# A change to a kernel

A Trainium2 kernel in raw Bass. Each change is traced through the code before it is run; then its result is given, and at the end why.

## The inputs

From the reference program:

~~~python
kernel_name = 'mk_lm_tower_d2_tok_ids1024_r4_a06ec1'
~~~

The reference program's inputs, by name, type and shape:

~~~text
x: int32 [8, 1024]
L0_tok_W: float32 [256, 8000]
L0_attn_Wqkv: float32 [16, 48]
L0_attn_bqkv: float32 [48]
L0_attn_Wr: float32 [256, 256]
L0_attn_br: float32 [256]
L0_ffn_gate_W: float32 [256, 4]
L0_ffn_gate_b: float32 [4]
L0_ffn_W1: float32 [4, 256, 256]
L0_ffn_b1: float32 [4, 256]
L0_ffn_g1: float32 [4, 256]
L0_ffn_be1: float32 [4, 256]
L0_ffn_W2: float32 [4, 256, 256]
L0_ffn_b2: float32 [4, 256]
L0_ffn_g2: float32 [4, 256]
L0_ffn_be2: float32 [4, 256]
L1_attn_x_kv: float32 [512, 1, 256]
L1_attn_to_q: float32 [64, 16, 256]
L1_attn_to_k: float32 [64, 16, 256]
L1_attn_to_v: float32 [64, 16, 256]
L1_attn_to_out: float32 [256, 64, 16]
L1_attn_for_pos_enc: float32 [64, 16, 256]
L1_ffn_w_gate: float32 [704, 256]
L1_ffn_w_up: float32 [704, 256]
L1_ffn_w_down: float32 [256, 704]
~~~

## The kernel

This version passes the check below. Parts that the changes do not touch are left out, as marked.

~~~python
from contextlib import ExitStack
import numpy as np
import concourse.bass as bass
from concourse import mybir
F32 = mybir.dt.float32
BF16 = mybir.dt.bfloat16
I32 = mybir.dt.int32
U32 = mybir.dt.uint32
ALU = mybir.AluOpType
ACT = mybir.ActivationFunctionType
AX = mybir.AxisListType
P = 128
B, S, D = 8, 1024, 256
VOCAB = 8000
TOKENS = B * S
TILES = TOKENS // P
TPB = S // P
HEADS, HE = 16, 16
HALVES = 2 * B
HPG = 4
EPS = 1e-5
# ... lines 22 to 30 stand in the diff
        u = 2 * (HPG * kt + hh)
        return [(u, P * kt, 512), (u + 1, 512, S)]
    return [(TPB * HPG + HPG * (kt - TPB // 2) + hh, P * kt, S)]
# ... lines 34 to 42 stand in the diff
        eng.wait_ge(waits[0][0], 1)
    for (sem, _), value in zip(waits, values):
        eng.wait_ge(sem, value)
AT = {
    0: {"LN_STATS": 1, "LN_NORM": 3, "XT": 6, "PV_COPY": 0, "TMP": 0, "PT": 5, "OT": 21, "WR": 22, "RSUM": 5, "SUF": 9, "QK": 8, "QK_STEP": 2, "MID_LAG": 2, "V": 12, "VG": 0, "LOAD": 11, "MX": 6, "MX_END": 29, "MX_CURVE": 1.2},
    1: {"PV_COPY": 0, "TMP": 0, "PT": 2, "WR": 1, "V": 8, "VG": 6, "LOAD": 6, "MX": 3, "MX_END": 28, "MX_CURVE": 1.2},
    "V_IN": 0, "WR_IN": 1,
# ... lines 50 to 56 stand in the diff
        others.setdefault(min(pos, 31), []).extend(events)
    if prologue:
# ... lines 59 to 77 left out
    if v:
        at(pos_of["V"], ("R", "V", "dve", 0), ("R", "V", "dve", 1))
# ... lines 80 to 94 stand in the diff
    events = []
    for pos in range(32 if scores else max(others, default=-1) + 1):
        if scores:
            kt, h = divmod(pos, HPG)
# ... lines 99 to 103 left out
def number(events, start):
    out, (u, dve, act) = [], start
    for e in events:
# ... lines 107 to 110 left out
        else:
            out.append(e)
    return out, (u, dve, act)
# ... lines 114 to 122 stand in the diff
    out, at = {}, (0, 0, 0)
    for name in ("init", "first", "loop", "last", "final"):
        out[name], end = number(sections[name], at)
        per = tuple(b - a for a, b in zip(at, end))
        out[name + "/per"] = per
        at = tuple(a + (HALVES - 2) * p for a, p in zip(at, per)) if name == "loop" else end
    assert out["loop/per"][0] % RING_BANKS == 0
    return out
def attention_one(nc, dram, h, shared):
    plans = plan()
    with ExitStack() as ctx:
        def sb(name, shape, dt=F32):
            return ctx.enter_context(nc.sbuf_tensor(name, shape, dt))
        def sem(name):
            return ctx.enter_context(nc.semaphore(name))
        w_qkv = sb("w_qkv", [P, 3, P])
        b_q = sb("b_q", [P, 2])
# ... lines 140 to 146 stand in the diff
        after = sb("after", [P, TPB])
# ... lines 148 to 154 left out
        parts = sb("parts", [P, 2, 3, S], BF16)
        Vh = sb("Vh", [P, TPB, P])
        Rsum = sb("Rsum", [P, TPB, P])
# ... lines 158 to 171 stand in the diff
        acc = sb("acc", [P, TPB, HPG, HE + 1])
        rden = sb("rden", [P, TPB, HPG])
# ... lines 174 to 176 left out
        ring = [ctx.enter_context(nc.psum_tensor(f"ring{i}", [P, 512], F32)) for i in range(RING_BANKS)]
        pv = ctx.enter_context(nc.psum_tensor("pv", [P, S], F32))
        minus_ok = sem("minus_ok")
        tok_in, w_in, const_ok, pool_c = sem("tok_in"), sem("w_in"), sem("const_ok"), sem("pool_c")
        gat0, gat1 = sem("gat0"), sem("gat1")
        filled, read_dve, read_act = sem("ring_filled"), sem("ring_read_dve"), sem("ring_read_act")
        mv_ok, rstd_ok, xn_ok = sem("mv_ok"), sem("rstd_ok"), sem("xn_ok")
# ... lines 184 to 195 stand in the diff
            eng.wait_ge(s, value)
# ... lines 197 to 204 left out
        def read_before(eng, section, num, how=lambda eng, w: wait(eng, *w)):
            first = [e for e in plans[section] if e[1] == "R" and e[3] == "dve"][0]
            how(eng, (read_dve, num(first[-1][1] - 1, 1)))
        def bank_free(pe, section, num, e):
            uses = [x for x in plans[section] if x[1] == "R"]
            k = uses.index(e)
            if k >= RING_BANKS:
                read(pe, section, num, uses[k - RING_BANKS])
            elif e[-1][0] >= RING_BANKS:
                first = [x for x in uses if x[3] == "dve"][0]
                wait(pe, read_dve, num(first[-1][1] - RING_BANKS + k, 1))
# ... lines 216 to 222 left out
        with nc.Block() as block:
            @block.sync
            def _(sp):
                sp.dma_start(tok[:], dram["tok"]).then_inc(tok_in, 16)
                sp.wait_ge(const_ok, 1)
                for i in range(8):
                    rows = slice(16 * i, 16 * i + 16)
                    sp.dma_start(w_qkv[rows, :, rows], dram["Wqkv"].rearrange("e (n f) -> e n f", n=3)).then_inc(w_in, 16)
                    sp.dma_start(b_q[rows, :], dram["bq"]).then_inc(w_in, 16)
# ... lines 232 to 258 stand in the diff
                    sp.dma_start(dst, src).then_inc(shared["ahead_in"], 16)
            @block.gpsimd
            def _(pool):
                k = [0]
                def link(ins):
                    k[0] += 1
                    ins.then_inc(pool_c, 1)
                    pool.wait_ge(pool_c, k[0])
                def triangle(t, keep, **kw):
                    link(nc.gpsimd.memset(t[:], 1.0))
                    link(nc.gpsimd.affine_select(out=t[:], in_=t[:], compare_op=keep, fill=0.0, **kw))
# ... lines 270 to 279 left out
                link(nc.gpsimd.memset(Vg[:, :, :, :, HE:HE + 1], 1.0))
                nc.gpsimd.memset(cand[:], 0.0).then_inc(const_ok, 1)
# ... lines 282 to 288 stand in the diff
                nc.gpsimd.tensor_copy(suf[:, :, :, HE], after[:, :, None].broadcast_to([P, TPB, 8])).then_inc(const_ok, 1)
                def run(section, hb, it):
                    num = numbers(section, it)
                    for e in plans[section]:
# ... lines 293 to 318 left out
                        elif kind == "RSUM":
                            read_before(pool, section, num, wait_apart)
                            for t in range(TPB - 2, -1, -1):
# ... lines 322 to 325 left out
                                if t:
                                    ins.then_inc(rsum_c, 1)
                                    pool.wait_ge(rsum_c, (TPB - 2) * hb + TPB - 1 - t)
# ... lines 329 to 342 stand in the diff
                            if gi:
                                read(pool, section, num, use(section, "SUF", 1))
# ... lines 345 to 364 left out
            def _(act):
                def run(section, hb, it):
                    num = numbers(section, it)
                    for e in plans[section]:
# ... lines 369 to 378 left out
                        elif kind == "R" and e[3] == "act":
                            act.wait_ge(filled, num(e[-1][0], 0) + 1)
                            src = ring[e[-1][0] % RING_BANKS]
                            if e[2] == "XT":
                                c = e[4]
                                nc.scalar.activation(xT[:, 512 * c:512 * c + 512], src[:], ACT.Copy).then_inc(read_act, 1)
                            elif e[2] == "QK":
                                w, c = e[4:6]
# ... lines 387 to 393 stand in the diff
                                                     bias=b_q[:, w:w + 1]).then_inc(read_act, 1)
                            elif e[2] == "OT":
                                c = e[4]
                                nc.scalar.activation(OT[:, 512 * c:512 * c + 512], src[:], ACT.Copy).then_inc(read_act, 1)
                        elif kind == "MID":
                            w, c = e[2:4]
                            act.wait_ge(rest_ok, 4 * (hb + 1) + 2 * w + c + 1)
                            nc.scalar.activation(parts[:, w, 1, 512 * c:512 * c + 512], f32part[:, c, :],
# ... lines 402 to 408 stand in the diff
                            act.wait_ge(pv_ok, 8 * g + 8)
# ... lines 410 to 415 left out
            def _(dve):
                nc.vector.memset(Ks[STACK:P, :, :, :], -1.0).then_inc(minus_ok, 1)
                dve.wait_ge(const_ok, 3)
                def run(section, hb, it):
                    num = numbers(section, it)
                    for e in plans[section]:
# ... lines 422 to 442 left out
                        elif kind == "VG":
# ... lines 444 to 448 left out
                            nc.vector.tensor_copy(Vg[:, nxt, :, :, 0:HE],
# ... lines 450 to 480 stand in the diff
                                j = e[4]
                                nc.vector.tensor_tensor(Vh[:, 4 * j:4 * j + 4, :], src[:].rearrange("p (t n) -> p t n", t=4),
                                                        b_v[:, None, :].broadcast_to([P, 4, P]), ALU.add).then_inc(read_dve, 1)
# ... lines 484 to 503 left out
            def _(pe):
# ... lines 505 to 507 left out
                def run(section, hb, it):
                    num = numbers(section, it)
                    for e in plans[section]:
                        gi, kind = e[0], e[1]
                        G = 2 * hb + gi
# ... lines 513 to 520 stand in the diff
                                                 Ks[0:ROWS, gi, hh, P * kt:P * kt + P],
                                                 Qs[0:ROWS, gi, hh, lo:hi], start=True, stop=True).then_inc(st_ok, 1)
                        elif kind == "PV":
# ... lines 524 to 531 left out
                            for lo, hi in ((P * kt, 512), (512, S)) if kt < 4 else ((P * kt, S),):
                                for hh in range(HPG):
                                    ins = nc.tensor.matmul(pv[32 * hh:32 * hh + 32, lo:hi], Vg[:, par, kt, hh, :],
# ... lines 535 to 540 stand in the diff
                            if e[2] == "XT":
# ... lines 542 to 552 left out
                            elif e[2] == "SUF":
                                read_before(pe, section, num)
                                pe.wait_ge(rsum_ok, hb + 1)
                                for t in range(4 * e[4], 4 * e[4] + 4):
                                    o = out[:, P * (t % 4):P * (t % 4) + P]
# ... lines 558 to 578 stand in the diff
                                    ins = nc.tensor.transpose(out[:, P * (t % 4):P * (t % 4) + P], pvS[:, P * t:P * t + P], ident[:])
                            elif e[2] == "OT":
# ... lines 581 to 591 left out
E4 = 4
KEYS = 8
PAIRS = HEADS // 2
# ... lines 595 to 609 left out
def prepare(nc, dram, w, wf, staged, staged_in):
    with ExitStack() as ctx:
        def sb(name, shape, dt=F32):
            return ctx.enter_context(nc.sbuf_tensor(name, shape, dt))
        def sem(name):
            return ctx.enter_context(nc.semaphore(name))
# ... lines 616 to 621 left out
        rows, left = sb("rows", [P, E4 * D // 64]), sb("left", [P, 2, E4 * D // 64])
# ... lines 623 to 629 left out
        ps = [ctx.enter_context(nc.psum_tensor(f"prep{i}", [P, 512], F32)) for i in range(4)]
        turn = [ctx.enter_context(nc.psum_tensor(f"turn{i}", [P, 512], F32)) for i in range(4)]
        kv_in, qo_in, loaded, rows_in, zeroed = sem("kv_in"), sem("qo_in"), sem("loaded"), sem("rows_in"), sem("zeroed")
# ... lines 633 to 638 stand in the diff
        for n in ("w_gate", "w_up"):
# ... lines 640 to 647 left out
        LOADS = [
            (w["W1"][:, 0], dram["W1"][:, 0:P, :].rearrange("e p n -> p e n")),
            (w["W1"][:, 1], dram["W1"][:, P:D, :].rearrange("e p n -> p e n")),
            (w["W2"][:, 0], dram["W2"][:, 0:P, :].rearrange("e p n -> p e n")),
# ... lines 652 to 658 stand in the diff
        ]
        with nc.Block() as block:
            @block.sync
            def _(sp):
                for n, b in enumerate(("b1", "b2")):
                    sp.dma_start(rows[64 * n:64 * n + 64, :], dram[b].rearrange("e (a b) -> (e a) b", b=E4 * D // 64)).then_inc(rows_in, 16)
                for dst, src in KV:
                    sp.dma_start(dst, src).then_inc(kv_in, 16)
                for dst, src in QO:
# ... lines 668 to 679 stand in the diff
                for n in ("w_gate", "w_up"):
# ... lines 681 to 683 left out
                act.dma_start(vals["w_down"][:].rearrange("p (c n) -> p c n", c=2),
                              dram["w_down"].rearrange("(c p) n -> p c n", p=P)).then_inc(w_in["w_down"], 16)
                for n in names:
# ... lines 687 to 692 stand in the diff
                nc.gpsimd.memset(w["minus_half4"][:], -0.5).then_inc(made, 1)
                nc.gpsimd.memset(w["ones_b"][:], 1.0).then_inc(made, 1)
# ... lines 695 to 721 left out
                    def link(ins, at):
                        ins.then_inc(step, 1)
                        dve.wait_ge(step, 6 * k + at)
# ... lines 725 to 818 left out
                            ins = nc.tensor.transpose(turn[b % 4][0:rows_, P * at:P * at + P], vals[n][:, lo:lo + rows_], w["ident"][:])
# ... lines 820 to 823 left out
def experts_and_attention_two(nc, dram, h, w):
# ... lines 825 to 831 left out
    with ExitStack() as ctx:
        def sb(name, shape, dt=F32):
            return ctx.enter_context(nc.sbuf_tensor(name, shape, dt))
        def two(name, shape, dt=F32):
            return [sb(f"{name}_{a}", shape, dt) for a in range(2)]
        def sem(name):
            return ctx.enter_context(nc.semaphore(name))
        def wait(eng, s, value):
            if isinstance(value, int) and value <= 0:
                return
            eng.wait_ge(s, value)
# ... lines 843 to 847 left out
        stB, mvB, rsB, rw, nmw = sb("stB", [P, E4, 6]), sb("mvB", [P, E4, 2]), sb("rsB", [P, E4]), sb("rw", [P, E4]), sb("nmw", [P, E4])
# ... lines 849 to 855 stand in the diff
# ... lines 856 to 860 left out
        sum_ps = ctx.enter_context(nc.psum_tensor("sum_ps", [P, 512], F32))
# ... lines 862 to 867 left out
# ... lines 868 to 873 stand in the diff
# ... lines 874 to 885 left out
        with nc.Block() as block:
            @block.tensor
            def _(pe):
                def run(i, par):
# ... lines 890 to 894 left out
                        nc.tensor.matmul(mm2[p][:], w["ones_b"][:], w["b2p"][:, 512 * p:512 * p + 512], start=True, stop=False)
# ... lines 896 to 909 left out
                                ins = nc.tensor.transpose(mmT[p][:, P * k:P * k + P], hN[:, e, P * c:P * c + P], w["ident"][:])
# ... lines 911 to 916 left out
                            nc.tensor.matmul(mm1[p][:], w["ones_b"][:], w["b1p"][:, 512 * p:512 * p + 512], start=True, stop=False)
# ... lines 918 to 921 left out
                    if on(i, 6) or on(i, 2):
                        wait(pe, be2_read, upto(i, 3))
                        wait(pe, out_read, upto(i, 7))
                        if on(i, 6):
                            pe.wait_ge(aw_ok, upto(i, 6))
# ... lines 927 to 933 stand in the diff
# ... lines 934 to 936 left out
                                ins = nc.tensor.transpose(in_ps[:, P * c:P * c + P], x2[other][:, P * c:P * c + P], w["ident"][:])
# ... lines 938 to 941 left out
                                ins = nc.tensor.transpose(in_ps[:, D + P * c:D + P * c + P], x3[:, P * c:P * c + P], w["ident"][:])
# ... lines 943 to 951 left out
                            nc.tensor.matmul(sum_ps[:, 0:D], wtT[:], w["be2"][:], start=True, stop=True).then_inc(be2_ok, 1)
# ... lines 953 to 968 left out
            def _(act):
                def run(i, par):
# ... lines 971 to 986 left out
                    if on(i, 6) or on(i, 2):
                        wait(act, awt_ok, upto(i, 6))
                        wait(act, wt4_ok, upto(i, 2))
# ... lines 990 to 996 stand in the diff
# ... lines 997 to 1014 left out
            def _(pool):
# ... lines 1016 to 1019 left out
                def run(i, par):
# ... lines 1021 to 1061 left out
                    if on(i, 5):
# ... lines 1063 to 1065 left out
                        nc.gpsimd.tensor_tensor(aw[:].rearrange("p (a b) -> p a b", a=HEADS), lx[:],
                                                lr[:, :, None].broadcast_to([P, HEADS, KEYS]), ALU.mult).then_inc(aw_ok, 1)
# ... lines 1068 to 1073 stand in the diff
                        dve.wait_ge(gate_c, 6 * i + at)
# ... lines 1075 to 1127 left out
                        nc.vector.tensor_tensor(ge[:], ge[:], w["before"][:], ALU.mult).then_inc(gate_c, 1)
# ... lines 1129 to 1154 left out
                    if on(i, 1):
# ... lines 1156 to 1162 stand in the diff
                        nc.vector.bn_aggr(mv3[:], st3[:]).then_inc(mv3_ok, 1)
# ... lines 1164 to 1199 left out
    HALF = INNER // 2
# ... lines 1201 to 1208 left out
        def sb(name, shape, dt=F32):
            return ctx.enter_context(nc.sbuf_tensor(name, shape, dt))
        def sem(name):
            return ctx.enter_context(nc.semaphore(name))
        def wait(eng, s, value):
            if isinstance(value, int) and value <= 0:
                return
            eng.wait_ge(s, value)
        def two(name, shape, dt=F32):
            return [sb(f"{name}_{a}", shape, dt) for a in range(2)]
# ... lines 1219 to 1232 left out
        st_ok, mv_ok, eps_ok, rs_ok, rsP_ok, x_ok, lift_ok = (sem("f_" + n) for n in ("st_ok", "mv_ok", "eps_ok", "rs_ok", "rsP_ok", "x_ok", "lift_ok"))
# ... lines 1234 to 1283 left out
                            nc.tensor.transpose(rest_ps[:, 0:P], src[:, 4 * P:5 * P], w["ident"][:])
                            ins = nc.tensor.transpose(rest_ps[0:LAST, 3 * P:4 * P], src[:, 5 * P:INNER], w["ident"][:])
                        if on(i, -1):
                            for c in range(2):
                                ins = nc.tensor.transpose(rest_ps[:, P * (1 + c):P * (2 + c)], src[:, INNER + P * c:INNER + P * c + P], w["ident"][:])
# ... lines 1289 to 1292 left out
                                ins = nc.tensor.transpose(four_ps[:, P * k:P * k + P], src[:, P * k:P * k + P], w["ident"][:])
# ... lines 1294 to 1423 left out
def build(nc, dram):
    with ExitStack() as ctx:
        def sb(name, shape, dt=F32):
            return ctx.enter_context(nc.sbuf_tensor(name, shape, dt))
        h = sb("h", [P, TILES, D])
        ident, ident_b = sb("ident", [P, P]), sb("ident_b", [P, P], BF16)
# ... lines 1430 to 1434 left out
        made = ctx.enter_context(nc.semaphore("ident_made"))
# ... lines 1436 to 1446 left out
        wf = {"ident": ident, "minus_half": minus_half, "w_gate": sb("q_w_gate", [P, 2, INNER]),
              "w_up": sb("q_w_up", [P, 2, INNER]), "down": sb("q_down", [P, CHUNKS, D])}
        with ExitStack() as inner:
# ... lines 1450 to 1458 stand in the diff
            experts_and_attention_two(nc, dram, h, w)
# ... lines 1460 to 1489 left out
    dram = {name: nc.dram_tensor(f"in_{name}", x.shape, mybir.dt.from_np(x.dtype), kind="ExternalInput").ap()
            for name, x in arrays.items()}
# ... lines 1492 to 1495 left out
~~~

## The check

Each version is built for the chip and then run in the instruction-level simulator with its race detector on. The run must end, and the outputs must be finite and agree with the reference within bounds. A version can fail by a data race, a semaphore race, a deadlock, NaN or inf, wrong values, a read of memory that it has not written, or a refusal by the build. The simulator fills memory that was never written with NaN and refuses most reads of bytes that still belong to an earlier tile.

## Change 1, to the kernel above

~~~diff
--- before.py
+++ after.py
@@ -22,9 +22,21 @@
 SOFT = 1.0 / float(np.sqrt(HE))
 STACK = 96
 ROWS = STACK + 2
-FULL_BANKS = [[(4, 0, 4)], [(7, 0, 4)], [(7, 4, 3), (1, 0, 1)], [(6, 0, 4)],
-              [(6, 4, 2), (2, 0, 2)], [(5, 0, 4)], [(5, 4, 1), (3, 0, 3)]]
-MAX_BANKS = len(FULL_BANKS) + 2
+PAIRS_MX = HPG // 2
+HALF = P // 2
+MAX_PLAN = [
+    ([(7, 0, 4)], None, (slice(7, 8), slice(0, 4))),
+    ([(7, 4, 4)], (3, 1), (slice(7, 8), slice(4, 8))),
+    ([(6, 0, 4)], None, (slice(6, 7), slice(0, 4))),
+    ([(5, 0, 4)], None, (slice(5, 6), slice(0, 4))),
+    ([(4, 0, 4)], None, (slice(4, 5), slice(0, 4))),
+    ([(3, 0, 4)], (3, 1), (slice(3, 4), slice(0, 4))),
+    ([(5, 4, 2), (6, 4, 2)], (1, 1), (slice(5, 7), slice(4, 6))),
+    ([(1, 0, 2), (2, 0, 2)], (1, 1), (slice(1, 3), slice(0, 2))),
+    ([(0, 0, 1), (2, 2, 1), (4, 4, 1), (6, 6, 1)], (0, 4), (slice(0, 8, 2), slice(7, 8))),
+]
+MAX_BANKS = len(MAX_PLAN)
+FUTURE = -2.0 ** 126
 SCORE_BANKS, RING_BANKS = 2, 4
 def score_units(kt, hh):
     if kt < TPB // 2:
@@ -34,9 +46,6 @@
 STAGE = 2 * HPG * S
 UNITS = TPB * HPG + TPB // 2 * HPG
 assert UNITS % SCORE_BANKS == 0
-def wait_each(eng, *waits):
-    for sem, value in waits:
-        eng.wait_ge(sem, value)
 def wait_apart(eng, *waits):
     values = [value if isinstance(value, int) else eng.to_reg(value) for _, value in waits]
     if not all(isinstance(value, int) for value in values):
@@ -50,7 +59,7 @@
 }
 ALONE = {"LN_STATS": 0, "LN_NORM": 1, "XT": 2, "QK": 8, "QK_STEP": 1, "MID_LAG": 1, "V": 12, "PV_COPY": 1, "TMP": 2, "PT": 5, "OT": 11,
          "WR": 14, "VG": 14, "LOAD": 14, "MX": 15, "MX_END": 31, "MX_CURVE": 1.0}
-def window(gi, ot, wr, tail, prologue, v, scores, following):
+def window(gi, ot, wr, tail, prologue, v, scores, following, load_max=False):
     others = {}
     pos_of = AT[gi] if scores else ALONE
     def at(pos, *events):
@@ -80,15 +89,18 @@
     if following:
         at(pos_of["VG"], ("VG",))
         at(pos_of["LOAD"], ("LOAD",))
+        if not scores:
+            at(pos_of["LOAD"], *(("LOAD_FIRST", p) for p in range(PAIRS_MX)))
         uses = []
-        for h in range(HPG):
+        for p in range(PAIRS_MX):
             for k in range(MAX_BANKS):
-                uses.append([("R", "MX", "dve", h, k)])
-                if h and k == 1:
-                    uses[-1].append(("MAX_FINAL", h - 1))
-                if h and k == 5:
-                    uses[-1].append(("R", "CT", "dve", h - 1))
-        uses.append([("MAX_FINAL", HPG - 1), ("R", "CT", "dve", HPG - 1), ("EQ",)])
+                uses.append([("R", "MX", "dve", 2 * p, k), ("R", "MX", "dve", 2 * p + 1, k)])
+                if p and k == 3:
+                    uses[-1] += [("R", "CT", "dve", p - 1)]
+                if p and k == 4 and load_max:
+                    uses[-1] += [("LOAD_MAX", p - 1)]
+            uses[-1] += [("MAX_FINAL", p)]
+        uses.append([("R", "CT", "dve", PAIRS_MX - 1), ("EQ",)] + ([("LOAD_MAX", PAIRS_MX - 1)] if load_max else []))
         lo, hi = pos_of["MX"], pos_of["MX_END"]
         for n, u in enumerate(uses):
             at(int(lo + (hi - lo) * (n / len(uses)) ** pos_of["MX_CURVE"]), *u)
@@ -114,9 +126,9 @@
 def plan():
     v1, wr1 = bool(AT["V_IN"]), bool(AT["WR_IN"])
     sections = {
-        "init": window(1, False, False, False, True, True, False, True),
-        "first": window(0, False, False, False, True, not v1, True, True) + window(1, False, False, True, False, v1, True, True),
-        "loop": window(0, True, not wr1, True, True, not v1, True, True) + window(1, False, wr1, True, False, v1, True, True),
+        "init": window(1, False, False, False, True, True, False, True, True),
+        "first": window(0, False, False, False, True, not v1, True, True, True) + window(1, False, False, True, False, v1, True, True, True),
+        "loop": window(0, True, not wr1, True, True, not v1, True, True, True) + window(1, False, wr1, True, False, v1, True, True, True),
         "last": window(0, True, not wr1, True, False, False, True, True) + window(1, False, wr1, True, False, False, True, False),
         "final": window(0, True, True, True, False, False, False, False),
     }
@@ -140,7 +152,8 @@
         b_v = sb("b_v", [P, P])
         w_r = sb("w_r", [P, 2, D])
         ident, ident_b = shared["ident"], shared["ident_b"]
-        lower = sb("lower", [P, P])
+        future = sb("future", [P, P], BF16)
+        ident2, future2 = sb("ident2", [P, 2, P], BF16), sb("future2", [P, 2, P], BF16)
         upper = sb("upper", [P, P])
         ones = sb("ones", [P, P])
         minus_half = sb("minus_half", [P, TPB])
@@ -158,14 +171,15 @@
         suf = sb("suf", [P, TPB, 8, HE + 1])
         Qs, Ks = (shared["stage"][:, STAGE * n // 2:STAGE * (n + 1) // 2].bitcast(BF16).rearrange("p (a h s) -> p a h s", a=2, h=HPG)
                   for n in range(2))
+        Qm, Km = sb("Qm", [P, PAIRS_MX, S], BF16), sb("Km", [P, PAIRS_MX, S], BF16)
         Vg = sb("Vg", [P, 2, TPB, HPG, 32])
         probs = sb("probs", [P, 8, S])
-        cand = sb("cand", [P, 2, TPB, 8])
+        cand = sb("cand", [P, 2, TPB, 9])
         count = sb("count", [P, TPB], I32)
         m32 = sb("m32", [P, 2, HPG, TPB])
         c12 = sb("c12", [P, 2, HPG, 2, TPB], BF16)
         cf = sb("cf", [P, 2, HPG, TPB])
-        ct = sb("ct", [16, 2, HPG, P], BF16)
+        ct = sb("ct", [32, 2, PAIRS_MX, P], BF16)
         eq = sb("eq", [P, 2, HPG, TPB])
         pvS = sb("pvS", [P, S])
         tmp = sb("tmp", [P, TPB, HPG, HE + 1])
@@ -184,12 +198,13 @@
         rest_ok, mid_ok, parts_ok = sem("rest_ok"), sem("mid_ok"), sem("parts_ok")
         stats_c, rs_c, rsum_c, rsum_ok = sem("stats_c"), sem("rs_c"), sem("rsum_c"), sem("rsum_ok")
         vg_ok = sem("vg_ok")
-        stack_in = [sem(f"stack_in{i}") for i in range(HPG)]
-        shift_in = [sem(f"shift_in{i}") for i in range(HPG)]
+        stack_in = [sem(f"stack_in{i}") for i in range(PAIRS_MX)]
+        shift_in = [sem(f"shift_in{i}") for i in range(PAIRS_MX)]
+        max_in = [sem(f"max_in{i}") for i in range(PAIRS_MX)]
         m_ok, cm_c, cm_ok, eq_ok = sem("m_ok"), sem("cm_c"), sem("cm_ok"), sem("eq_ok")
         st_ok, exp_ok, mask_ok, pv_ok, pvS_ok = sem("st_ok"), sem("exp_ok"), sem("mask_ok"), sem("pv_ok"), sem("pvS_ok")
         tmp_ok, rd_ok, o_ok = sem("tmp_ok"), sem("rd_ok"), sem("o_ok")
-        WEIGHTS = 8 * 2 + 2
+        WEIGHTS = 8 * 2 + 2 + 8
         def wait(eng, s, value):
             if isinstance(value, int) and value <= 0:
                 return
@@ -232,27 +247,48 @@
                 sp.dma_start(b_v[:].rearrange("p (a b) -> p a b", a=8),
                              dram["bqkv"][None, None, 32:48].broadcast_to([P, 8, 16])).then_inc(w_in, 16)
                 sp.dma_start(w_r[:], dram["Wr"].rearrange("(c p) n -> p c n", p=P)).then_inc(w_in, 16)
+                sp.wait_ge(const_ok, 3)
+                for j in range(2):
+                    for i in range(2):
+                        rows, half = slice(HALF * j, HALF * j + HALF), slice(HALF * i, HALF * i + HALF)
+                        sp.dma_start(ident2[rows, i, :], ident_b[half, :]).then_inc(w_in, 16)
+                        sp.dma_start(future2[rows, i, :], future[half, :]).then_inc(w_in, 16)
                 def run(section, hb, it):
                     num = numbers(section, it)
                     for e in plans[section]:
                         g, par = 2 * hb + e[0] + 1, (e[0] + 1) % 2
                         if e[1] == "LOAD":
-                            sp.wait_ge(parts_ok, 4 * (hb + 1 + e[0]))
-                            wait(sp, st_ok, UNITS * (g - 1))
+                            if section == "loop":
+                                wait_apart(sp, (parts_ok, 4 * (hb + 1 + e[0])), (st_ok, UNITS * (g - 1) + 2 * HPG))
+                            else:
+                                sp.wait_ge(parts_ok, 4 * (hb + 1 + e[0]))
+                                wait(sp, st_ok, UNITS * (g - 1) + 2 * HPG)
                             for hh in range(HPG):
                                 rows = slice(16 * (HPG * par + hh), 16 * (HPG * par + hh) + 16)
                                 def put(stack, lo, n, src):
-                                    sp.dma_start(stack[lo:lo + 16 * n, par, hh, :], src).then_inc(stack_in[hh], 16)
+                                    sp.dma_start(stack[lo:lo + 16 * n, par, hh, :], src).then_inc(stack_in[hh // 2], 16)
                                 put(Qs, 0, 3, parts[rows, 0, 0:3, :])
                                 put(Ks, 0, 3, parts[rows, 1, 0:1, :].broadcast_to([16, 3, S]))
                                 put(Qs, 48, 2, parts[rows, 0, 0:2, :])
                                 put(Ks, 48, 2, parts[rows, 1, 1:2, :].broadcast_to([16, 2, S]))
                                 put(Qs, 80, 1, parts[rows, 0, 0:1, :])
                                 put(Ks, 80, 1, parts[rows, 1, 2:3, :])
+                        elif e[1] in ("LOAD_FIRST", "LOAD_MAX"):
+                            p, first = e[2], e[1] == "LOAD_FIRST"
+                            if first:
+                                wait_apart(sp, (parts_ok, 4 * (hb + 2)))
+                            else:
+                                wait_apart(sp, (parts_ok, 4 * (hb + 2)), (m_ok, PAIRS_MX * g + p + 1))
+                            lo = 16 * (HPG * (par if first else 1 - par) + 2 * p)
+                            rows = slice(lo, lo + 32)
+                            for i in range(2):
+                                sp.dma_start(Qm[i:P:2, p, :], parts[rows, 0, i:i + 1, :].broadcast_to([32, 2, S])).then_inc(max_in[p], 16)
+                                sp.dma_start(Km[i:P:2, p, :], parts[rows, 1, 0:2, :]).then_inc(max_in[p], 16)
                         elif e[1] == "R" and e[2] == "CT":
-                            hh = e[4]
                             read(sp, section, num, e)
-                            sp.dma_start(Qs[STACK:ROWS, par, hh, :], ct[:, par, hh, :]).then_inc(shift_in[hh], 16)
+                            for i in range(2):
+                                sp.dma_start(Qs[STACK:ROWS, par, 2 * e[4] + i, :],
+                                             ct[16 * i:16 * i + 16, par, e[4], :]).then_inc(shift_in[e[4]], 16)
                 sections(sp, run)
                 sp.wait_ge(st_ok, UNITS * 2 * HALVES)
                 for dst, src in shared["ahead"]:
@@ -282,7 +318,9 @@
                 nc.gpsimd.memset(ones[:], 1.0).then_inc(pool_c, 1)
                 k[0] += 1
                 link(nc.gpsimd.memset(minus_half[:], -0.5))
-                triangle(lower, ALU.is_gt, base=0, pattern=[[-1, P]], channel_multiplier=1)
+                link(nc.gpsimd.memset(future[:], 0.0))
+                link(nc.gpsimd.affine_select(out=future[:], in_=future[:], compare_op=ALU.is_gt, fill=FUTURE, base=0,
+                                             pattern=[[-1, P]], channel_multiplier=1))
                 triangle(upper, ALU.is_ge, base=0, pattern=[[-1, P]], channel_multiplier=1)
                 link(nc.gpsimd.iota(count[:], pattern=[[-P, TPB]], base=S, channel_multiplier=-1))
                 link(nc.gpsimd.tensor_copy(after[:], count[:]))
@@ -329,14 +367,15 @@
                                 else:
                                     ins.then_inc(rsum_ok, 1)
                         elif kind == "MAX_FINAL":
-                            g, par, hh = G + 1, (gi + 1) % 2, e[2]
-                            wait_apart(pool, (m_ok, HPG * g + hh + 1))
-                            c = c12[:, par, hh]
-                            nc.gpsimd.tensor_copy(c[:, 0, :], m32[:, par, hh, :]).then_inc(cm_c, 1)
-                            pool.wait_ge(cm_c, 2 * (HPG * g + hh) + 1)
-                            nc.gpsimd.tensor_tensor(c[:, 1, :], m32[:, par, hh, :], c[:, 0, :], ALU.subtract).then_inc(cm_c, 1)
-                            pool.wait_ge(cm_c, 2 * (HPG * g + hh) + 2)
-                            nc.gpsimd.tensor_tensor(cf[:, par, hh, :], c[:, 0, :], c[:, 1, :], ALU.add).then_inc(cm_ok, 1)
+                            g, par, n = G + 1, (gi + 1) % 2, PAIRS_MX * (G + 1) + e[2]
+                            two = slice(2 * e[2], 2 * e[2] + 2)
+                            wait_apart(pool, (m_ok, n + 1))
+                            c1, c2, m = c12[:, par, two, 0, :], c12[:, par, two, 1, :], m32[:, par, two, :]
+                            nc.gpsimd.tensor_copy(c1, m).then_inc(cm_c, 1)
+                            pool.wait_ge(cm_c, 2 * n + 1)
+                            nc.gpsimd.tensor_tensor(c2, m, c1, ALU.subtract).then_inc(cm_c, 1)
+                            pool.wait_ge(cm_c, 2 * n + 2)
+                            nc.gpsimd.tensor_tensor(cf[:, par, two, :], c1, c2, ALU.add).then_inc(cm_ok, 1)
                         elif kind == "TMP":
                             g, par = G - 1, (gi + 1) % 2
                             pool.wait_ge(eq_ok, g + 1)
@@ -387,7 +426,9 @@
                                 if w == 0 and c == 0:
                                     act.wait_ge(w_in, 16 * WEIGHTS)
                                     for s in stack_in:
-                                        wait(act, s, 96 * 2 * (hb + 1))
+                                        wait(act, s, 16 * 12 * 2 * (hb + 1))
+                                    for s in max_in:
+                                        wait(act, s, 16 * 4 * 2 * (hb + 1))
                                 wait(act, parts_ok, 4 * (hb + 1) + 2 * w + c - 1)
                                 nc.scalar.activation(f32part[:, c, :], src[:], ACT.Identity, bias=b_q[:, w:w + 1])
                                 nc.scalar.activation(parts[:, w, 0, 512 * c:512 * c + 512], src[:], ACT.Identity,
@@ -402,7 +443,7 @@
                                                  ACT.Copy).then_inc(mid_ok, 1)
                         elif kind == "EQ":
                             g, par = G + 1, (gi + 1) % 2
-                            act.wait_ge(cm_ok, HPG * (g + 1))
+                            act.wait_ge(cm_ok, PAIRS_MX * (g + 1))
                             nc.scalar.activation(eq[:, par], cf[:, par], ACT.Exp, scale=-SOFT).then_inc(eq_ok, 1)
                         elif kind == "PV_COPY":
                             g = G - 1
@@ -450,31 +491,22 @@
                                                   Vh[:, :, 64 * nxt:64 * nxt + 64].rearrange("p t (h e) -> p t h e", h=HPG)).then_inc(vg_ok, 1)
                         elif kind == "MAX_FINAL":
                             read(dve, section, num, [x for x in plans[section] if x[0] == gi and x[1] == "R" and x[2] == "MX"
-                                                     and x[4:6] == (e[2], MAX_BANKS - 1)][0])
-                            nc.vector.tensor_reduce(m32[:, nxt, e[2], :], cand[:, e[2] % 2], AX.X, ALU.max).then_inc(m_ok, 1)
+                                                     and x[4:6] == (2 * e[2] + 1, MAX_BANKS - 1)][0])
+                            nc.vector.tensor_reduce(m32[:, nxt, 2 * e[2]:2 * e[2] + 2, :], cand[:], AX.X, ALU.max).then_inc(m_ok, 1)
                         elif kind == "R" and e[3] == "dve":
                             src = ring[e[-1][0] % RING_BANKS]
-                            masked = e[2] == "MX" and e[5] >= len(FULL_BANKS)
-                            (wait_apart if masked else wait_each)(dve, (filled, num(e[-1][0], 0) + 1))
+                            dve.wait_ge(filled, num(e[-1][0], 0) + 1)
                             if e[2] == "MX":
                                 hh, k = e[4:6]
-                                c = cand[:, hh % 2]
-                                if k < len(FULL_BANKS):
-                                    at = 0
-                                    for i, j, n in FULL_BANKS[k]:
-                                        ins = nc.vector.tensor_reduce(
-                                            c[:, i, j:j + n], src[:, P * at:P * (at + n)].rearrange("p (a b) -> p a b", a=n),
-                                            AX.X, ALU.max)
-                                        at += n
-                                else:
-                                    for a in range(4):
-                                        i = 4 * (k - len(FULL_BANKS)) + a
-                                        ins = nc.vector.tensor_tensor_reduce(
-                                            src[:, P * a:P * a + P], src[:, P * a:P * a + P], lower[:], 1.0, 0.0,
-                                            ALU.mult, ALU.max, c[:, i, 7:8])
+                                if k == 0:
+                                    wait(dve, m_ok, PAIRS_MX * g + hh // 2)
+                                tiles, cols = MAX_PLAN[k][2]
+                                c = cand[:, hh % 2, tiles, cols]
+                                ins = nc.vector.tensor_reduce(
+                                    c, src[:].rearrange("p (t a b) -> p t a b", t=c.shape[1], b=P), AX.X, ALU.max)
                                 ins.then_inc(read_dve, 1)
                             elif e[2] == "CT":
-                                nc.vector.tensor_copy(ct[:, nxt, e[4], :], src[0:16, 0:64].bitcast(BF16)).then_inc(read_dve, 1)
+                                nc.vector.tensor_copy(ct[:, nxt, e[4], :], src[0:32, 0:64].bitcast(BF16)).then_inc(read_dve, 1)
                             elif e[2] == "V":
                                 if section != "init":
                                     dve.wait_ge(rsum_ok, hb + 1)
@@ -513,8 +545,9 @@
                         g, nxt = G + 1, (gi + 1) % 2
                         if kind == "S":
                             kt, hh = e[2:]
-                            if kt == 0:
-                                pe.wait_ge(shift_in[hh], 16 * (G + 1))
+                            if kt == 0 and hh % 2 == 0:
+                                pe.wait_ge(stack_in[hh // 2], 16 * 12 * (G + 1))
+                                pe.wait_ge(shift_in[hh // 2], 16 * 2 * (G + 1))
                             for u, lo, hi in score_units(kt, hh):
                                 wait(pe, exp_ok, UNITS * G + u + 1 - SCORE_BANKS)
                                 nc.tensor.matmul(scoresT[u % SCORE_BANKS][:, lo % 512:(hi - 1) % 512 + 1],
@@ -535,6 +568,43 @@
                                                            probs[:, (4 * kt + hh) % 8, lo:hi], start=(kt == 0),
                                                            stop=(kt == (3 if hi == 512 else 7)), tile_position=(0, 32 * hh))
                             ins.then_inc(pv_ok, 1)
+                        elif kind == "R" and e[2] == "MX":
+                            hh, k = e[4:6]
+                            if hh % 2:
+                                continue
+                            pair = e, [x for x in plans[section] if x[:4] == e[:4] and x[4:6] == (hh + 1, k)][0]
+                            if k == 0:
+                                pe.wait_ge(max_in[hh // 2], 16 * 4 * (g + 1))
+                            for x in pair:
+                                bank_free(pe, section, num, x)
+                            out = [ring[x[-1][0] % RING_BANKS] for x in pair]
+                            half = [slice(HALF * i, HALF * i + HALF) for i in range(2)]
+                            runs, diagonal, _ = MAX_PLAN[k]
+                            every = diagonal == (0, 4)
+                            def mask(at, n, start, stop):
+                                for i in range(2):
+                                    for j in range(2):
+                                        ins = nc.tensor.matmul(out[j][:, P * at:P * (at + n)], ident2[half[j], i, :],
+                                                               future2[half[j], i:i + 1, :].broadcast_to([HALF, n, P]),
+                                                               start=start and i == 0, stop=stop and i == 1,
+                                                               tile_position=(half[j].start, 0))
+                                        if stop and i == 1 and at + n == 4:
+                                            ins.then_inc(filled, 1)
+                            if every:
+                                mask(0, 4, True, False)
+                            at = 0
+                            for i, j, n in runs:
+                                masked = not every and diagonal == (at + n - 1, 1)
+                                stop = at + n == 4 if every else not masked
+                                for x in range(2):
+                                    ins = nc.tensor.matmul(out[x][:, P * at:P * (at + n)], Qm[half[x], hh // 2, P * i:P * i + P],
+                                                           Km[half[x], hh // 2, P * j:P * (j + n)], start=not every, stop=stop,
+                                                           tile_position=(half[x].start, 0))
+                                    if at + n == 4 and stop:
+                                        ins.then_inc(filled, 1)
+                                at += n
+                                if masked:
+                                    mask(at - 1, 1, False, True)
                         elif kind == "R":
                             bank_free(pe, section, num, e)
                             out = ring[e[-1][0] % RING_BANKS]
@@ -558,21 +628,10 @@
                                     ins = nc.tensor.matmul(o, upper[:], Vh[:, t, :], start=True, stop=(t == TPB - 1))
                                     if t < TPB - 1:
                                         ins = nc.tensor.matmul(o, ones[:], Rsum[:, t, :], start=False, stop=True)
-                            elif e[2] == "MX":
-                                hh, k = e[4:6]
-                                if k == 0:
-                                    pe.wait_ge(stack_in[hh], 96 * (g + 1))
-                                blocks = FULL_BANKS[k] if k < len(FULL_BANKS) else [
-                                    (i, i, 1) for i in range(4 * (k - len(FULL_BANKS)), 4 * (k - len(FULL_BANKS)) + 4)]
-                                at = 0
-                                for i, j, n in blocks:
-                                    ins = nc.tensor.matmul(out[:, P * at:P * (at + n)], Qs[0:STACK, nxt, hh, P * i:P * i + P],
-                                                           Ks[0:STACK, nxt, hh, P * j:P * (j + n)], start=True, stop=True)
-                                    at += n
                             elif e[2] == "CT":
-                                pe.wait_ge(cm_ok, HPG * g + e[4] + 1)
-                                ins = nc.tensor.transpose(out[0:16, 0:64].bitcast(BF16),
-                                                          c12[:, nxt, e[4]].rearrange("p c t -> p (c t)"), ident_b[:])
+                                pe.wait_ge(cm_ok, PAIRS_MX * g + e[4] + 1)
+                                ins = nc.tensor.transpose(out[0:32, 0:64].bitcast(BF16),
+                                                          c12[:, nxt, 2 * e[4]:2 * e[4] + 2].rearrange("p h c t -> p (h c t)"), ident_b[:])
                             elif e[2] == "PT":
                                 pe.wait_ge(pvS_ok, 2 * (G - 1) + e[5] + 1)
                                 for t in range(4 * e[5], 4 * e[5] + 4):
@@ -633,6 +692,7 @@
         turned, turned_sb, proj, spread = sem("turned"), sem("turned_sb"), sem("proj"), sem("spread")
         mixed, mixed_sb, split, made = sem("mixed"), sem("mixed_sb"), sem("split"), sem("made2")
         w_in = {n: sem("loaded_" + n) for n in WIDTH}
+        padding = sem("padding")
         padded, step, scaled, on_grid, down_grid, turned_w, kept = (sem(n) for n in (
             "padded", "step", "scaled", "on_grid", "down_grid", "turned_w", "kept"))
         banks = []
@@ -652,7 +712,6 @@
             (w["W2"][:, 1], dram["W2"][:, P:D, :].rearrange("e p n -> p e n")),
             (w["g1"][:], dram["g1"]), (w["be1"][:], dram["be1"]),
             (w["g2"][:], dram["g2"].rearrange("e n -> (e n)")[None, :].broadcast_to([P, E4 * D])),
-            (w["be2"][:], dram["be2"]),
             (w["gate"][:], dram["gate_W"].rearrange("(c p) e -> p c e", p=P)),
             (w["gate_b"][:], dram["gate_b"][None, :].broadcast_to([P, E4])),
             (w["br"][:], dram["br"][None, :].broadcast_to([P, D])),
@@ -668,12 +727,14 @@
                     sp.dma_start(dst, src).then_inc(qo_in, 16)
                 for dst, src in LOADS:
                     sp.dma_start(dst, src).then_inc(loaded, 16)
+                sp.wait_ge(padding, 3)
+                sp.dma_start(w["be2"][0:E4, :], dram["be2"]).then_inc(loaded, 16)
                 sp.wait_ge(split, 5)
                 for n, b in enumerate(("b1p", "b2p")):
                     for c in range(3):
                         sp.dma_start(w[b][c:c + 1, :], pieces[64 * n:64 * n + 64, c, :]).then_inc(rows_in, 16)
                 sp.wait_ge(rows_in, 32 + 96)
-                sp.wait_ge(loaded, 16 * len(LOADS))
+                sp.wait_ge(loaded, 16 * (len(LOADS) + 1))
             @block.scalar
             def _(act):
                 whole = (CHUNKS - 1) * P
@@ -687,6 +748,8 @@
                     act.wait_ge(w_in[n], 32 if n != "w_down" else 16)
             @block.gpsimd
             def _(pool):
+                for n in ("be2", "b1p", "b2p"):
+                    nc.gpsimd.memset(w[n][:], 0.0).then_inc(padding, 1)
                 nc.gpsimd.memset(kp[:], 0.0).then_inc(zeroed, 1)
                 nc.gpsimd.memset(vb[:], 0.0).then_inc(zeroed, 1)
                 nc.gpsimd.memset(w["M"][:], 0.0).then_inc(zeroed, 1)
@@ -849,7 +912,7 @@
         z, u, both = two("z", [P, E4, D]), two("u", [P, E4, D]), sb("both", [P, D])
         gs, gt, ge, rank = sb("gs", [P, E4]), sb("gt", [P, E4, E4]), sb("ge", [P, E4, E4]), sb("rank", [P, E4])
         gm, gd, gx, gy, gsum, gr = (sb(n, [P, k]) for n, k in (("gm", 1), ("gd", E4), ("gx", E4), ("gy", E4), ("gsum", 1), ("gr", 1)))
-        wt, wk, wtT = two("wt", [P, E4]), two("wk", [P, E4]), sb("wtT", [E4, P])
+        wt, wk, wtT = two("wt", [P, P]), two("wk", [P, E4]), sb("wtT", [P, P])
         st3, mv3, rs3 = sb("st3", [P, 6]), sb("mv3", [P, 2]), sb("rs3", [P, 1])
         x3, x3T = sb("x3", [P, D]), sb("x3T", [P, 2, P])
         lg, lm, lx, ls, lr = sb("lg", [P, HEADS, KEYS]), sb("lm", [P, HEADS]), sb("lx", [P, HEADS, KEYS]), sb("ls", [P, HEADS]), sb("lr", [P, HEADS])
@@ -868,6 +931,7 @@
         z_ok, u_ok, both_ok, h2_ok = sem("z_ok"), sem("u_ok"), sem("both_ok"), sem("h2_ok")
         gate_ok, gs_ok, gate_c, gy_c, gd_ok, gx_ok = (sem(n) for n in ("gate_ok", "gs_ok", "gate_c", "gy_c", "gd_ok", "gx_ok"))
         wt_ok, wk_ok, wt4_ok, wtT_ok, be2_ok, be2_read = (sem(n) for n in ("wt_ok", "wk_ok", "wt4_ok", "wtT_ok", "be2_ok", "be2_read"))
+        wt_zero = sem("wt_zero")
         st3_ok, mv3_ok, eps3_ok, rs3_ok, x3_ok, xt3_ok, x3T_ok = (sem(n) for n in (
             "st3_ok", "mv3_ok", "eps3_ok", "rs3_ok", "x3_ok", "xt3_ok", "x3T_ok"))
         logit_ok, lg_ok, lm_ok, ld_ok, lx_ok, ls_ok, lr_ok = (sem(n) for n in (
@@ -927,7 +991,7 @@
                             nc.tensor.transpose(sum_ps[:, 0:P], aw[:], w["ident"][:]).then_inc(awt_ok, 1)
                         if on(i, 2):
                             pe.wait_ge(wt_ok, upto(i, 2))
-                            nc.tensor.transpose(sum_ps[0:E4, P:2 * P], wt[same][:], w["ident"][:]).then_inc(wt4_ok, 1)
+                            nc.tensor.transpose(sum_ps[:, P:2 * P], wt[same][:], w["ident"][:]).then_inc(wt4_ok, 1)
                     if on(i, -1) or on(i, 4):
                         wait(pe, gs_ok, upto(i, 0))
                         wait(pe, lg_ok, upto(i, 5))
@@ -990,7 +1054,7 @@
                         if on(i, 6):
                             nc.scalar.activation(awT[:], sum_ps[:, 0:P], ACT.Copy).then_inc(awT_ok, 1)
                         if on(i, 2):
-                            nc.scalar.activation(wtT[:], sum_ps[0:E4, P:2 * P], ACT.Copy).then_inc(wtT_ok, 1)
+                            nc.scalar.activation(wtT[:], sum_ps[:, P:2 * P], ACT.Copy).then_inc(wtT_ok, 1)
                     if on(i, 5):
                         act.wait_ge(ld_ok, upto(i, 5))
                         wait(act, aw_ok, upto(i, 6))
@@ -1068,6 +1132,9 @@
                 iterations(pool, run)
             @block.vector
             def _(dve):
+                for a in range(2):
+                    nc.vector.memset(wt[a][:], 0.0).then_inc(wt_zero, 1)
+                dve.wait_ge(wt_zero, 2)
                 def run(i, par):
                     same, other = par, 1 - par
                     def gate_after(at):
@@ -1156,7 +1223,7 @@
                         t = i - 1
                         dve.wait_ge(gy_c, 3 * t + 3)
                         wait(dve, wt4_ok, t - 1)
-                        nc.vector.tensor_scalar(wt[other][:], gy[:], gr[:], None, ALU.mult).then_inc(wt_ok, 1)
+                        nc.vector.tensor_scalar(wt[other][:, 0:E4], gy[:], gr[:], None, ALU.mult).then_inc(wt_ok, 1)
                         nc.vector.tensor_scalar(wk[other][:], gy[:], gr[:], None, ALU.mult).then_inc(wk_ok, 1)
                     if on(i, 3):
                         wait_apart(dve, (st3_ok, i - 3 + 1))
@@ -1450,9 +1517,9 @@
             def wsb(name, shape, dt=F32):
                 return inner.enter_context(nc.sbuf_tensor("w_" + name, shape, dt))
             w = {"ident": ident, "W1": wsb("W1", [P, 2, E4, D]), "W2": wsb("W2", [P, 2, E4, D]), "g1": wsb("g1", [P, 2 * E4]),
-                 "be1": wsb("be1", [P, 2 * E4]), "g2": wsb("g2", [P, E4 * D]), "be2": wsb("be2", [E4, D]),
+                 "be1": wsb("be1", [P, 2 * E4]), "g2": wsb("g2", [P, E4 * D]), "be2": wsb("be2", [P, D]),
                  "gate": wsb("gate", [P, 2, E4]), "gate_b": wsb("gate_b", [P, E4]), "br": wsb("br", [P, D]),
-                 "b1p": wsb("b1p", [3, 1024], BF16), "b2p": wsb("b2p", [3, 1024], BF16), "ones_b": wsb("ones_b", [3, P], BF16),
+                 "b1p": wsb("b1p", [P, 1024], BF16), "b2p": wsb("b2p", [P, 1024], BF16), "ones_b": wsb("ones_b", [P, P], BF16),
                  "M": wsb("M", [P, 2, B, P]), "VO": wsb("VO", [P, D]), "neg": wsb("neg", [P, B, KEYS]),
                  "before": wsb("before", [P, E4, E4]), "minus_half4": wsb("minus_half4", [P, E4])}
             prepare(nc, dram, w, wf, staged, staged_in)
~~~

### Trace

1. Hunks in order.
- Constants: `MAX_PLAN` (9 banks) replaces `FULL_BANKS`; adds `HALF`, `PAIRS_MX`, `FUTURE`.
- `wait_each` is dropped.
- `window`/`plan`: MX is emitted per pair; adds `LOAD_FIRST`, `LOAD_MAX` and the flag `load_max`.
- Buffers: `future`, `ident2`, `future2`, `Qm`, `Km`; `cand` gets 9 columns; `ct` gets 32 rows.
- Semaphores: `stack_in` and `shift_in` per pair, new `max_in`, `WEIGHTS` + 8.
- SP: mask copies, LOAD wait, max loads, CT DMAs. Pool: `future`, MAX_FINAL. ACT: three counts. DVE: reduces. PE: S waits, MX branch, CT.
- `prepare`/experts: `be2`, `b1p`, `b2p`, `ones_b`, `wt`, `wtT` padded to 128; semaphores `padding`, `wt_zero`.

2. Does `MAX_PLAN` cover each tile (i, j) with j ≤ i?
- Row 7: k=0 and k=1. Row 6: k=2, k=6, and k=8 for (6,6). Row 5: k=3, k=6. Row 4: k=4 and k=8.
- Row 3: k=5. Rows 1 and 2: k=7, with (2,2) in k=8. Row 0: k=8.
- Diagonals masked: k=1 slot 3 is (7,7); k=5 slot 3 is (3,3); k=6 slot 1 is (5,5); k=7 slot 1 is (1,1); k=8 all four.
The `cand` slices have shapes [1,4], [2,2] and [4,1], matching `t=c.shape[1]` and 512 columns. The cover is complete.

3. Query 0 has only masked keys. Does its maximum become -2^126, so that `ACT.Exp, scale=-SOFT` overflows? `cand` is memset to 0.0 and column 8 is in no slice, so the reduce over 9 columns gives at least 0. The old product with `lower` also put zeros in the maximum. `is_gt` keeps 0 where p > column and fills the rest, the same strict triangle. -2^126 is exact in bf16 and finite after adding a score.

4. MX on PE, pair p. `out[x]` takes only operands at partitions 64x with row tile 64x, so each bank sees one row tile. The Trainium skill's PSUM page warns about two row tiles in one bank; here they go to two ring banks.
- k=0: one run, start and stop, one `filled` per bank.
- k=1: the run has stop False and no increment; `mask(3, 1, False, True)` adds the two identity halves and increments each bank at i=1.
- k=6: run (5,4,2), mask on slot 1 with 1+1=2 so no increment, then run (6,4,2) increments. Its `start` clears bits of the whole bank but not data, and nothing accumulates in the first half afterwards.
- k=8: the mask starts over 512 columns, i=1 accumulates, four runs accumulate, the last increments.
Two increments per pair, even bank first, as `num(u)+1` expects. Some columns never see `stop`; that page says the last flag has no effect on hardware.

5. Ring accounting. Before: 4·9+4 = 40 uses per window, 80 per loop. Now 36+2 = 38, 76 per loop. The change of 4 keeps the `% RING_BANKS` assertion. The odd event is skipped by `continue`, after the even event called `bank_free` for both. Their readers are earlier uses, so neither waits for itself. The last event of window 1 lies near int(3+25·(18/19)^1.2)=26, after PT, so the last four uses (MX, MX, MX, CT) remain DVE reads, as the cross-section wait requires.

6. `Qm`/`Km` contents. `Qm[i:P:2, p, :]` has 64 rows; source row r, copy j lands on partition 4r+2j+i. `Km` gets part j there. Head 2p is on 0..63 and head 2p+1 on 64..127; the sum is over all q_i·k_j. The partition step is in dim 0 alone, which the DMA page's rule permits; i=0 and i=1 write disjoint partitions. The [64,S] against [32,2,S] form resembles the `put` calls.

7. `max_in`: four DMAs per pair and group, 64.
- init, hb=-1: SP g=0, par=0. `LOAD_FIRST` waits `parts_ok` 4; PE waits 64. `LOAD_MAX(0)` waits `m_ok` 1 and loads group 1.
- first, window 0: g=1, PE waits 128; `LOAD_MAX` waits `parts_ok` 8 and loads rows of 1-par=0, group 2. Window 1: g=2, loads group 3 of the same half.
- Loop end, hb=14, window 1: g=30 loads group 31. "last" loads nothing more.
Each reload follows `m_ok` for that pair, so PE has read `Qm` and passed its wait. ACT waits 128·(hb+1) before overwriting `parts`; those are groups 0..2hb+1, all issued by the previous window. No different increments meet.

8. LOAD now waits `UNITS*(g-1)+8`. Could this deadlock with ACT's `stack_in` wait at QK? Window 0, pos 0..3 issues the 8 units of kt=0; their exps precede QK at pos 8 on ACT. So `st_ok` reaches 8 units, LOAD runs, `stack_in` reaches 192·2·(hb+1). The 8 units also prove PE passed its waits on `stack_in` and `shift_in`, so the next increments follow them. Two heads × 6 DMAs is 12 and two CT DMAs is 2, both matching. SP's `LOAD_MAX` may stall for `parts_ok`, but ACT needs only the earlier LOAD.

9. `cand` is now one buffer for both pairs. DVE at k=0 waits `m_ok` `2g+p`, the completion of the preceding MAX_FINAL. MAX_FINAL waits on the read at (2p+1, 8). `g` on DVE would be bound in lines left out. Pool's `cm_c` runs 2n+1, 2n+2; `cm_ok` runs 2g+p+1; EQ needs 2(g+1). CT: 32 columns to `out[0:32]`, split 16 and 16 into 2×1024 elements. `ct`, `c12` and `m32` reuse is ordered through `filled`.

10. Constants: 16+2+8 = 26 equals `WEIGHTS`. SP waits `const_ok` 3, the count DVE uses; the printed last increment follows the linked `future`. PE reaches `ident2` through ACT's `w_in` wait, `parts_ok`, the SP loads and `max_in`. Each byte is written first.

11. Experts. Pool zeroes `be2`, `b1p`, `b2p`; SP waits 3 before the `be2` DMA and issues bias rows later, so padding precedes them. `ones_b` rows 3..127 multiply zeros. `wt` columns 4..127 are zeroed and waited before `run`; `wtT` rows 4..127 are zero against zero `be2` rows. `sum_ps[:, P:2P]` stays in the columns used before, with the same waits. `loaded` ends at `len(LOADS)+1`. Other waits on `loaded`, if any, are in lines left out.

12. SBUF grows about 9 KiB in attention; the total cannot be formed because many allocations are left out. Semaphore count falls there.

13. No fault is established. The riskiest new access is the reload of `Qm`/`Km` under PE reads, closed by `(m_ok, PAIRS_MX * g + p + 1)`. Residual doubt is space and builder acceptance of the row tiles. The forecast is a pass.

Verdict before the run: it passes the check (chance of passing: 75 in 100).

### Result

The version passed the check. It also gave the right result on a Trainium2 chip.

## Why change 1 passed

A near version failed with a data race:

~~~text
PsumBankConflict: PSUM bank conflict (core 0): PE WRITE(ring2) and the earlier PE WRITE(ring2) both use PSUM bank 4, partitions 0-31, and nothing orders them: the earlier instruction is PE instruction #25 and engine PE is only synchronized with PE instructions through #20. PSUM collision: two Tensor Engine matmuls from different row tiles (stationary operands at SBUF partitions 0 and 64, tiling mode 64x128) write the same PSUM bank quadrant (partitions 0-127 and 0-127) without ordering. The PE array runs different row tiles of one tiling mode concurrently; on trn2 this is NRT error 1004 (PSUM_COLLISION) at 4 or more fp32 columns per matmul and silently wrong sums at 1-2 columns.
[cut]
~~~

From that version to this one (the hunks that bear on the fault; one other is left out):

~~~diff
--- before.py
+++ after.py
@@ -153,5 +153,6 @@
         w_r = sb("w_r", [P, 2, D])
         ident, ident_b = shared["ident"], shared["ident_b"]
-        future = sb("future", [P, 4, P], BF16)
+        future = sb("future", [P, P], BF16)
+        ident2, future2 = sb("ident2", [P, 2, P], BF16), sb("future2", [P, 2, P], BF16)
         upper = sb("upper", [P, P])
         ones = sb("ones", [P, P])
@@ -204,5 +205,5 @@
         st_ok, exp_ok, mask_ok, pv_ok, pvS_ok = sem("st_ok"), sem("exp_ok"), sem("mask_ok"), sem("pv_ok"), sem("pvS_ok")
         tmp_ok, rd_ok, o_ok = sem("tmp_ok"), sem("rd_ok"), sem("o_ok")
-        WEIGHTS = 8 * 2 + 2
+        WEIGHTS = 8 * 2 + 2 + 8
         def wait(eng, s, value):
             if isinstance(value, int) and value <= 0:
@@ -247,4 +248,10 @@
                              dram["bqkv"][None, None, 32:48].broadcast_to([P, 8, 16])).then_inc(w_in, 16)
                 sp.dma_start(w_r[:], dram["Wr"].rearrange("(c p) n -> p c n", p=P)).then_inc(w_in, 16)
+                sp.wait_ge(const_ok, 3)
+                for j in range(2):
+                    for i in range(2):
+                        rows, half = slice(HALF * j, HALF * j + HALF), slice(HALF * i, HALF * i + HALF)
+                        sp.dma_start(ident2[rows, i, :], ident_b[half, :]).then_inc(w_in, 16)
+                        sp.dma_start(future2[rows, i, :], future[half, :]).then_inc(w_in, 16)
                 def run(section, hb, it):
                     num = numbers(section, it)
@@ -314,5 +321,5 @@
                 link(nc.gpsimd.memset(future[:], 0.0))
                 link(nc.gpsimd.affine_select(out=future[:], in_=future[:], compare_op=ALU.is_gt, fill=FUTURE, base=0,
-                                             pattern=[[0, 4], [-1, P]], channel_multiplier=1))
+                                             pattern=[[-1, P]], channel_multiplier=1))
                 triangle(upper, ALU.is_ge, base=0, pattern=[[-1, P]], channel_multiplier=1)
                 link(nc.gpsimd.iota(count[:], pattern=[[-P, TPB]], base=S, channel_multiplier=-1))
@@ -578,10 +585,9 @@
                                 for i in range(2):
                                     for j in range(2):
-                                        r = half[(i + j) % 2]
-                                        ins = nc.tensor.matmul(out[j][:, P * at:P * (at + n)], ident_b[r, :],
-                                                               future[r, 0:n, :].rearrange("p a b -> p (a b)"),
+                                        ins = nc.tensor.matmul(out[j][:, P * at:P * (at + n)], ident2[half[j], i, :],
+                                                               future2[half[j], i:i + 1, :].broadcast_to([HALF, n, P]),
                                                                start=start and i == 0, stop=stop and i == 1,
-                                                               tile_position=(r.start, 0))
-                                        if stop and i == 1:
+                                                               tile_position=(half[j].start, 0))
+                                        if stop and i == 1 and at + n == 4:
                                             ins.then_inc(filled, 1)
                             if every:
~~~

The easiest place to break is the diagonal mask, which adds a 128-row identity product, in two 64-row halves, to banks that 64-row score matmuls also write. The Trainium skill's PSUM page says that different row tiles may not write one bank at the same time, and the message reports a breach of that rule.

The near version chose `r = half[(i + j) % 2]`. For `out[0]`, the score run and mask step i=0 sit at row 0, but step i=1 sits at row 64. The message reports that collision: ring2, stationary partitions 0 and 64. The exact pair is likely an i=1 mask against an earlier row-0 write to the bank.

Here both mask steps use `half[j]`, with `tile_position=(half[j].start, 0)`. Both identity halves are therefore needed on both partition halves. `ident2` and `future2` supply them through the eight DMAs that wait `const_ok` 3 and are counted by `WEIGHTS`. Each bank of a pair then sees one row tile, `Qm[half[x]]` included.

The same lines settle a second defect, not run in the near version: its mask incremented `filled` at every i=1 stop, so, if its score-run lines were the ones printed for this version, k=6 and k=7 would have counted twice per bank. `at + n == 4` removes the extra increment.

The trace in hindsight. The forecast was right. Step 4 decided it: "each bank sees one row tile", and its count of two `filled` increments per pair also holds for k=6 and k=7. Step 10 closed who writes `ident2` and the count of 26.

Step 12 is false where it says "grows about 9 KiB". The named tiles add 256 + 512 + 512 + 4096 + 4096 + 64 and give back 512 for `lower` and 1024 for `ct`, a net 8000 bytes. Its semaphore claim holds, eight becoming six.

Step 8 rests on left-out exp lines, and step 9 on a left-out binding of `g`. The pass settles the doubts about space and builder acceptance of the row tiles; the correct chip result supports the tiling there too.

To carry over. When a contraction is split into 64-row tiles of one tiling mode that run at once, list for every PSUM bank quadrant the start partition of each stationary operand, added mask matmuls included, and check that one bank quadrant gets one row tile, unless PE has waited for or drained the earlier write, and each use of a bank one `filled` increment.
